# A change to a kernel

A Trainium2 kernel in raw Bass. Each change is traced through the code before it is run; then its result is given, and at the end why.

## The inputs

The reference program's inputs, by name, type and shape:

~~~text
x: float32 [32, 64, 512]
ctx_4096: float32 [32, 64, 512]
g_xattn: float32 [1]
g_ffn: float32 [1]
L0_xattn_Wq: float32 [32, 64]
L0_xattn_bq: float32 [32]
L0_xattn_Wk: float32 [32, 64]
L0_xattn_bk: float32 [32]
L0_xattn_Wv: float32 [64, 64]
L0_xattn_bv: float32 [64]
L0_xattn_gamma: float32 [1]
L0_ffn_w_gate: float32 [1376, 512]
L0_ffn_w_up: float32 [1376, 512]
L0_ffn_w_down: float32 [512, 1376]
L0_ffn_ri_in: int32 [512]
L0_ffn_ri_mid: int32 [1376]
~~~

## The kernel

This version passes the check below. Parts that the changes do not touch are left out, as marked.

~~~python
import math
from contextlib import ExitStack
import concourse.bass as bass
from concourse import mybir
ALU = mybir.AluOpType
ACT = mybir.ActivationFunctionType
AX_X = mybir.AxisListType.X
F32 = mybir.dt.float32
F16 = mybir.dt.float16
I32 = mybir.dt.int32
RMAX = bass.bass_isa.ReduceOp.max
P = 128
BLK = 16
# ... lines 14 to 18 left out
LN_P_SCALE = 10 * math.log(2)
MAX_SCALE = 256.0
EXPONENT = 0x7F800000
ROUND_INT = 1.5 * 2.0 ** 23
ROUND_FP8 = 1.5 * 2.0 ** 20
ROUND_FP8_LEAST = ROUND_FP8 * 2.0 ** -6
W_TOP = 16.0
MAG_SCALE = 2.0 ** 20 * (1 - 2.0 ** -8)
# ... lines 27 to 34 left out
    def step(self, ins):
        self.eng.wait_ge(self.sem, self.mark(ins))
# ... lines 37 to 40 left out
def flamingo_block(nc, x, ctx_in, w_gu_t, w_down_t, wq_t, wk_t, wv_t, cols, ri_in, ri_mid, out):
    TOK, N = x.shape
    HID = w_down_t.shape[0]
    CH = wv_t.shape[0]
    QK = wq_t.shape[1]
    TILES = TOK // P
    NT = N // P
    IT = -(-HID // P)
    NB, HB = N // BLK, HID // BLK
# ... lines 50 to 54 left out
    def rows(it):
        return min(P, HID - it * P)
# ... lines 57 to 61 left out
    with ctx:
        def sb(name, shape, dt=F32):
            return ctx.enter_context(nc.sbuf_tensor(name, shape, dt))
        def sem(name):
            return ctx.enter_context(nc.semaphore(name))
        PS = ctx.enter_context(nc.psum_tensor("PS", [P, 8, 512], F32))
# ... lines 68 to 70 left out
        WDG = sb("w_down", [P, IT * N])
        wd_hi = WDG[:, 0:IT * N // 2].bitcast(F16)
        wd_lo = WDG[:, IT * N // 2:IT * N].bitcast(F16)
        H = sb("H", [P, TILES * HID])
        XG = sb("XG", [P, NT * TOK])
        ident = sb("ident", [P, P])
        col = sb("col", [P, 8])
        idx_in = sb("idx_in", [P, NT], I32)
        idx_mid = sb("idx_mid", [P, IT], I32)
        wq2, wk2 = (XG[:, NT * TOK - 256 + 64 * i:NT * TOK - 192 + 64 * i] for i in range(2))
        wv2 = XG[:, NT * TOK - 128:NT * TOK]
        sc = sb("sc", [P, 32])
        T1, T1G, T1GBV, T2 = (sc[:, i:i + 1] for i in range(4))
        W_MAX, W_POW, W_UP, W_DOWN = (sc[:, 4 + 2 * i:6 + 2 * i] for i in range(4))
# ... lines 85 to 87 left out
        NEG_LEAST, ROUND = sc[:, 28:29], sc[:, 29:30]
        ln = sb("ln", [P, 7 * TILES])
        mv = ln[:, 5 * TILES:7 * TILES]
        var, rstd, nmr, ln_a, ln_b = (ln[:, i * TILES:(i + 1) * TILES] for i in range(5))
        a_max = sb("a_max", [P, TILES])
        xg = [sb(f"xg{i}", [P, N]) for i in range(2)]
        qa_all = sb("qa_all", [P, 3 * N])
        mixed = sb("mixed", [P, 2 * NT * P + 2 * 464])
# ... lines 96 to 102 left out
        WDR = XG[:, 0:NT * HID]
        NWB = IT * 2 * NB + NT * HB
        wsc = XG[:, NT * HID:NT * HID + 2 * NWB]
        ws, wr = wsc[:, 0:NWB], wsc[:, NWB:2 * NWB]
        assert NT * HID + 2 * NWB <= NT * TOK - 256
        X0 = (TILES * HID - TILES * N)
        X = H[:, X0:]
        h_at = 0
        def in_h(n):
            nonlocal h_at
            h_at += n
            assert h_at <= X0
            return H[:, h_at - n:h_at]
        qk_hl = [XG[:, (8 + i) * N:(9 + i) * N].bitcast(F16) for i in range(2)]
        p32 = [in_h(2 * N) for _ in range(2)]
        z0 = [in_h(N) for _ in range(2)]
        z = [in_h(N) for _ in range(2)]
        on = [in_h(N) for _ in range(2)]
        xts = [in_h(N) for _ in range(4)]
        p_hi = [in_h(N).bitcast(F16) for _ in range(4)]
        p_lo = [in_h(N).bitcast(F16) for _ in range(4)]
        assert h_at <= IT * 2 * N
        h_at = IT * 2 * N
        q_st = [in_h(N // 2).bitcast(F16) for _ in range(4)]
        k_st = [in_h(N // 2).bitcast(F16) for _ in range(4)]
        assert h_at == IT * 2 * N + 4 * N
        stats = in_h(TILES * 6)
        xn = [xg[i][:, :] for i in range(2)]
        ct = [cut(qa_all, N) for _ in range(2)]
        VW = NT * 2 * (CH + 1)
        v_hi = [cut(mixed, VW // 2 + 4).bitcast(F16) for _ in range(2)]
        v_lo = [cut(mixed, VW // 2 + 4).bitcast(F16) for _ in range(2)]
        nmx = cut(mixed, 4 * 2)
        nm16 = cut(mixed, 4 * 2).bitcast(F16)
        nm32 = cut(mixed, NT)
        inv_scale = cut(mixed, NT)
        rsum = cut(mixed, 4 * 2)
        ident16 = cut(mixed, P // 2).bitcast(F16)
        qa = [qa_all[:, i * N:(i + 1) * N] for i in range(3)]
        a_blk = sb("a_blk", [P, 4 * NB])
        at_hi = [mixed[:, i * NT * P // 2:(i + 1) * NT * P // 2].bitcast(F16) for i in range(2)]
        at_lo = [mixed[:, (2 + i) * NT * P // 2:(3 + i) * NT * P // 2].bitcast(F16) for i in range(2)]
        sg = [mixed[:, 2 * NT * P + 464 * i:2 * NT * P + 464 * (i + 1)] for i in range(2)]
        h_blk = sb("h_blk", [P, TILES * HB])
        h_top = sb("h_top", [P, TILES])
        rc_tmp = ln[:, 0:HB]
        hA = [XG[:, i * HID:(i + 1) * HID] for i in range(2)]
        ATW = IT * P
        ht_hi = [qa_all[:, i * ATW // 2:(i + 1) * ATW // 2].bitcast(F16) for i in range(2)]
        ht_lo = [mixed[:, i * ATW // 2:(i + 1) * ATW // 2].bitcast(F16) for i in range(2)]
        y_out = [GT[:, i * N:(i + 1) * N] for i in range(2)]
        OUT_N = SELECT // BLK
        NORMAL = HID - SELECT
        MG = PS[:, 3:6, :].rearrange("p b c -> p (b c)")
        o_q = MG[:, HID:HID + SELECT]
        o_r, o_m = MG[:, 0:SELECT], MG[:, SELECT:2 * SELECT]
        o_top, o_inv = MG[:, 2 * SELECT:2 * SELECT + OUT_N], MG[:, 2 * SELECT + OUT_N:2 * SELECT + 2 * OUT_N]
        o_t = XG[:, 2 * HID:2 * HID + SELECT]
        o_s, o_rs = (XG[:, 2 * HID + SELECT + i * OUT_N:2 * HID + SELECT + (i + 1) * OUT_N] for i in range(2))
        HT = PS[:, 0:3, :].rearrange("p b c -> p (b c)")
        RCP = (NT - 1) * TOK
        assert 2 * HID + SELECT + 2 * OUT_N <= RCP and HB <= P and HID + SELECT <= 3 * 512
        small_loaded = sem("small_loaded")
        x_loaded = sem("x_loaded")
        ident_zeroed = sem("ident_zeroed")
# ... lines 168 to 173 left out
        gu_staged = sem("gu_staged")
        w_scaled = sem("w_scaled")
        w_divided = sem("w_divided")
        w_rounded = sem("w_rounded")
# ... lines 178 to 180 left out
        down_staged = sem("down_staged")
        dve_steps = sem("dve_steps")
        w_max_rows = sem("w_max_rows")
        w_max_all = sem("w_max_all")
        w_power = sem("w_power")
        w_quantised = sem("w_quantised")
        w_back = sem("w_back")
        w_upper = sem("w_upper")
        w_lower = sem("w_lower")
# ... lines 190 to 194 left out
        bc = lambda ap, nb: ap.rearrange("p (b o) -> p b o", o=1).broadcast_to([ap.shape[0], nb, BLK])
        blk = lambda ap: ap.rearrange("p (b e) -> p b e", e=BLK)
# ... lines 197 to 205 left out
        constants_set = sem("constants_set")
# ... lines 207 to 283 left out
        def products_read(eng, ii, u):
            n = 3 * u + 2
            k = ii * 3 - 3 + n // 2 + 1
            since(eng, gate_up_done[n % 2], k)
        E = TILES // 2
# ... lines 289 to 294 stand in the diff
            sp.dma_start(idx_mid[:, :], ri_mid).then_inc(small_loaded, 16)
            sp.dma_start(col[:, :], cols).then_inc(small_loaded, 16)
            sp.wait_ge(zeros_set, 1)
            for h in range(2):
                lo, hi = h * CH, (h + 1) * CH
                sp.dma_start(wq2[lo:hi, h * QK:(h + 1) * QK], wq_t).then_inc(attn_weights_loaded, 16)
                sp.dma_start(wk2[lo:hi, h * QK:(h + 1) * QK], wk_t).then_inc(attn_weights_loaded, 16)
                sp.dma_start(wv2[lo:hi, lo:hi], wv_t).then_inc(attn_weights_loaded, 16)
            sp.wait_ge(gu_gathered, NT * 16)
            for t in range(TILES):
                sp.dma_start(X[:, t * N:(t + 1) * N], x[t * P:(t + 1) * P, :]).then_inc(x_loaded, 16)
            for it in range(IT):
                sp.wait_ge(w_quantised, NT + it + 1)
                sp.dma_start(wt_scratch[it * P:it * P + rows(it), :], wst[it][0:rows(it), :]).then_inc(gu_stored, 16)
# ... lines 309 to 314 left out
            def stack(ii, u, b):
# ... lines 316 to 320 left out
                qh, ql = (qk_hl[u][b * QK:(b + 1) * QK, i * N:(i + 1) * N] for i in range(2))
                kh, kl = (qk_hl[u][(2 + b) * QK:(3 + b) * QK, i * N:(i + 1) * N] for i in range(2))
                for dst, parts in ((q_st[n], (qh, qh, ql)), (k_st[n], (kh, kl, kh))):
                    for i, part in enumerate(parts):
                        sp.dma_start(dst[i * QK:(i + 1) * QK, :], part).then_inc(qk_stacked[n], 16)
# ... lines 326 to 359 left out
            sp.wait_ge(x1_stored, TILES * 16)
# ... lines 361 to 374 left out
            for i in range(4):
                sp.wait_ge(x1t_stored[i], TILES // 4 * 16)
            sp.wait_ge(x1_stored, TILES * 16)
        @block.gpsimd
        def _(pool):
# ... lines 380 to 385 left out
            nc.gpsimd.memset(ROUND, ROUND_INT)
            nc.gpsimd.memset(ident[:, :], 0.0).then_inc(ident_zeroed, 1)
            pool.wait_ge(ident_zeroed, 1)
            nc.gpsimd.affine_select(out=ident[:, :], in_=ident[:, :], compare_op=ALU.not_equal, fill=1.0, base=0,
                                    pattern=[[-1, P]], channel_multiplier=1).then_inc(ident_ready, 1)
            pool.wait_ge(small_loaded, 48)
            for it in range(IT):
                r = rows(it)
                pool.indirect_dma_start(WDG[0:r, it * N:(it + 1) * N], None, w_down_t,
                                        bass.IndirectOffsetOnAxis(ap=idx_mid[0:r, it:it + 1], axis=0)).then_inc(down_gathered, 16)
# ... lines 396 to 419 stand in the diff
            for it in range(IT):
                r = rows(it)
                pool.indirect_dma_start(WR[0:r, it * 2 * N:(it + 1) * 2 * N], None, wt_scratch,
                                        bass.IndirectOffsetOnAxis(ap=idx_mid[0:r, it:it + 1], axis=0)).then_inc(gu_regathered, 16)
            pool.wait_ge(ln_scales, 1)
            def p_lower(ii, n, half):
# ... lines 426 to 428 left out
                nc.gpsimd.tensor_tensor(p_lo[slot], p32[half], p_hi[slot], ALU.subtract).then_inc(p_lower_ready[half], 1)
            def split_max(ii, n):
# ... lines 431 to 436 left out
                nc.gpsimd.tensor_tensor(nm32, m, inv_scale, ALU.mult)
                nc.gpsimd.tensor_tensor(v[:, :, 0], m, inv_scale, ALU.mult).then_inc(max_upper_ready, 1)
                since(pool, max_upper_ready, g + 1)
                nc.gpsimd.tensor_tensor(v[:, :, 1], nm32, v[:, :, 0], ALU.subtract).then_inc(max_split, 1)
            def residual_base(ii, u):
                since(pool, z0_ready[u], ii + 1)
                since(pool, x1_ready[u], ii)
                nc.gpsimd.tensor_tensor(z[u], z0[u], X[:, bass.ds(ii * (2 * N) + u * N, N)],
                                        ALU.add).then_inc(z_ready[u], 1)
# ... lines 446 to 469 left out
            pool.wait_ge(x1_transposed, TILES)
# ... lines 471 to 475 left out
            def times_scale(ii, u):
                A = qa[0]
                since(pool, a_rounded[u], ii + 1)
                nc.gpsimd.tensor_tensor(blk(A), blk(A), bc(a_blk[:, u * NB:(u + 1) * NB], NB), ALU.mult).then_inc(a_rescaled[u], 1)
            def outliers_times_scale(tmp, done, count):
                o_res, o_s = tmp[:, 0:SELECT], tmp[:, 2 * SELECT:2 * SELECT + SELECT // BLK]
                nc.gpsimd.tensor_tensor(blk(o_res), blk(o_res), bc(o_s, SELECT // BLK), ALU.mult).then_inc(done, 1)
                since(pool, done, count)
            def add_outliers(ii, u):
# ... lines 485 to 488 left out
                nc.gpsimd.tensor_tensor(A[:, N - SELECT:N], A[:, N - SELECT:N], qa[1][:, 0:SELECT],
                                        ALU.add).then_inc(a_quantised[u], 1)
# ... lines 491 to 526 left out
            def final(ii, u):
                since(pool, y_scaled_ready, ii * 2 + u + 1)
                since(pool, x1_loaded[u], ii * 16 + 16)
                nc.gpsimd.tensor_tensor(xg[u][:, :], y_out[u], xg[u][:, :], ALU.add).then_inc(out_ready[u], 1)
            def down_pass(ii, ahead):
                for u in range(2):
# ... lines 533 to 536 left out
                    elif not (isinstance(ii, int) and ii == 0):
# ... lines 538 to 553 left out
        def _(pe):
            pe.wait_ge(ident_ready, 1)
            pe.wait_ge(down_gathered, IT * 16)
            for ot in range(NT):
                b = 1 + 3 * (ot % 2)
                if ot >= 2:
                    pe.wait_ge(down_staged, ot - 1)
                for it in range(IT):
                    r = rows(it)
                    last = nc.tensor.transpose(PS[:, b + it // 4, (it % 4) * P:(it % 4) * P + r],
                                               WDG[0:r, it * N + ot * P:it * N + (ot + 1) * P], ident[0:r, 0:r])
                last.then_inc(down_transposed, 1)
            pe.wait_ge(down_staged, NT)
            pe.wait_ge(gu_gathered, NT * 16)
            for it in range(IT):
                b = 2 * (it % 2)
                if it >= 2:
                    pe.wait_ge(gu_staged, it - 1)
                r = rows(it)
                for w in range(2):
                    for jt in range(NT):
# ... lines 575 to 591 stand in the diff
                    pe.wait_ge(gu_regathered, IT * 16)
                    pe.wait_ge(w_upper, n - 3)
                    pe.wait_ge(w_lower, n - 3)
                    r = rows(it)
                    for jt in range(NT):
                        c = it * 2 * N + w * N + jt * P
                        done = nc.tensor.transpose(PS[:, 2 + n % 4, jt * P:jt * P + r], WR[0:r, c:c + P], ident[0:r, 0:r])
                    done.then_inc(w_back, 1)
            pe.wait_ge(attn_weights_loaded, 6 * 16)
            pe.wait_ge(constants_set, 11)
            PR, RT = PS[:, 6, :], PS[:, 7, :]
            def project_q(ii, u):
# ... lines 604 to 606 left out
                nc.tensor.matmul(PR[0:2 * QK, :], wq2[:, :], xn[u], start=True, stop=True).then_inc(q_projected, 1)
            def project_k(ii, u):
                since(pe, ctx_loaded[u], ii * 16 + 16)
                nc.tensor.matmul(PR[2 * QK:4 * QK, :], wk2[:, :], ct[u], start=True, stop=True).then_inc(k_projected, 1)
# ... lines 611 to 618 left out
            def scores(ii, n, half):
# ... lines 620 to 624 left out
                for j in range(2):
                    nt = 2 * half + j
                    last = nc.tensor.matmul(PS[:, j, :], q_st[n][0:3 * QK, nt * P:(nt + 1) * P], k_st[n][0:3 * QK, :],
# ... lines 628 to 679 left out
            def attention_pass(ii, ahead):
                first = isinstance(ii, int) and ii == 0
                for n in range(4):
# ... lines 683 to 696 left out
                    if not (first and n == 0):
                        product_v(ipb, np_, 0)
                    if more1:
                        if b == 0 and not (first and n < 4):
# ... lines 701 to 709 left out
                    if b == 1:
                        if a1 <= ahead:
                            project_v(i1, u1, (i2, u2) if a2 <= ahead else (ii, u))
                        if not (first and u == 0):
                            out_transpose(ip, up, g + 2 if more1 else g + 1)
                    if not (first and n == 0):
# ... lines 716 to 719 left out
            def x1_transpose(t):
                pe.wait_ge(x1_normalised, t + 1)
                if t >= 2:
                    pe.wait_ge(x1_staged, t - 1)
                else:
                    pe.wait_ge(maxima_ready[1], 4 * PAIRS)
# ... lines 726 to 735 stand in the diff
            gate_up_weights_back(6, 9)
            project_k(0, 1)
            gate_up_weights_back(9, 12)
            project_v(0, 0, (0, 1))
            scores(0, 0, 0)
            gate_up_weights_back(12, 14)
            scores(0, 0, 1)
            gate_up_weights_back(14, 17)
            maxima_to_rows(0, 0, None)
            scores(0, 1, 0)
            gate_up_weights_back(17, 19)
            scores(0, 1, 1)
            gate_up_weights_back(19, 22)
            pe.wait_ge(w_upper, 3 * IT)
            pe.wait_ge(w_lower, 3 * IT)
# ... lines 751 to 757 left out
            for t in range(6, TILES):
                x1_transpose(t)
            pe.wait_ge(x1_staged, TILES)
            def gathered_back(ii, u):
                since(pe, gathered_out[u], ii)
                since(pe, a_exponents[u], ii)
                for jt in range(NT):
                    if isinstance(ii, int) and ii == 0:
                        pe.wait_ge(x_gathered[0], NT * 16)
                        tile = XG[:, jt * TOK + u * P:jt * TOK + (u + 1) * P]
                    else:
                        tile = xg[u][:, jt * P:(jt + 1) * P]
                    last = nc.tensor.transpose(PS[:, 4 + u, jt * P:(jt + 1) * P], tile, ident[:, :])
# ... lines 771 to 813 left out
            def h_transpose(ii, u):
# ... lines 815 to 822 left out
                for it in range(IT):
                    r = rows(it)
                    last = nc.tensor.transpose(PS[0:r, it // 4, (it % 4) * P:(it % 4 + 1) * P],
                                               hA[u][:, it * P:it * P + r], ident[:, :])
                last.then_inc(h_transposed[u], 1)
            def down(ii, u):
# ... lines 829 to 832 left out
                for it in range(IT):
                    r = rows(it)
                    for a, b in ((ht_hi, wd_hi), (ht_hi, wd_lo), (ht_lo, wd_hi)):
                        last = nc.tensor.matmul(PS[:, 6 + u, :], a[u][0:r, it * P:(it + 1) * P],
# ... lines 837 to 848 left out
        def _(act):
# ... lines 850 to 853 left out
            def down_weights_out(ot):
                b = 1 + 3 * (ot % 2)
                act.wait_ge(down_transposed, ot + 1)
                nc.scalar.copy(WDR[:, ot * HID:(ot + 1) * HID],
                               PS[:, b:b + 3, :].rearrange("p b c -> p (b c)")[:, 0:HID]).then_inc(down_staged, 1)
            def gate_up_weights_out(it):
                act.wait_ge(gu_transposed, it + 1)
                r = rows(it)
                b = 2 * (it % 2)
                nc.scalar.copy(wst[it][0:r, :].rearrange("p (w j) -> p w j", w=2),
                               PS[0:r, b:b + 2, :]).then_inc(gu_staged, 1)
# ... lines 865 to 871 stand in the diff
            round_w(1)
            out = 0
            for k in range(2, len(w_items)):
                while out < min(IT, 2 * k - 2):
# ... lines 876 to 887 stand in the diff
                    r = rows(it)
                    act.wait_ge(w_back, n + 1)
                    nc.scalar.activation(w_hi.rearrange("p (j w i) -> p j w i", j=NT, w=2)[:, :, w, it * P:it * P + r],
                                         PS[:, 2 + n % 4, :].rearrange("p (j i) -> p j i", j=NT)[:, :, 0:r], ACT.Identity,
                                         scale=W_UP[:, 0:1]).then_inc(w_upper, 1)
# ... lines 893 to 895 left out
            sqrt_var(1, 0, TILES)
            PR, RT = PS[:, 6, :], PS[:, 7, :]
            def normalise(ii, u):
                since(act, q_projected, ii * 2 + u - 1)
                t = ii * 2 + u
                nc.scalar.activation(xn[u], X[:, bass.ds(t * N, N)], ACT.Identity, scale=rstd[:, bass.ds(t, 1)],
                                     bias=nmr[:, bass.ds(t, 1)]).then_inc(xn_ready[u], 1)
            def residual_start(ii, u):
                since(act, ctx_loaded[u], ii * 16 + 16)
                since(act, z_ready[u], ii)
                nc.scalar.activation(z0[u], ct[u], ACT.Identity, scale=T1, bias=T1GBV).then_inc(z0_ready[u], 1)
# ... lines 907 to 909 left out
            def qk_upper(ii, u):
                since(act, k_projected, ii * 2 + u + 1)
                halves_free(ii, u)
                nc.scalar.activation(qk_hl[u][:, 0:N], PR, ACT.Identity, bias=col[:, 4:5]).then_inc(qk_upper_ready, 1)
            def v_upper(ii, u):
                since(act, v_projected, ii * 2 + u + 1)
                since(act, pv_done[1], ii * 4 - 4 + 2 * u + 2)
                nc.scalar.copy(v_hi[u][:, 0:NT * 2 * (CH + 1)].rearrange("p (m c) -> p m c", c=CH + 1)[:, :, 0:CH],
                               PR.rearrange("p (m c) -> p m c", c=CH)).then_inc(v_upper_ready, 1)
            def rows_out(ii, n):
                since(act, max_rows_made, ii * 4 + n + 1)
                since(act, scores_t_ready[1], ii * 4 + n - 3)
                r = slice(3 * QK, 3 * QK + 2)
                nc.scalar.copy(q_st[n][r, :], RT[r, :]).then_inc(max_rows_stacked, 1)
            def exp(ii, n, half):
# ... lines 925 to 927 left out
                nc.scalar.activation(p32[half], PS[:, 2:4, :].rearrange("p b c -> p (b c)"), ACT.Exp).then_inc(exp_ready[half], 1)
# ... lines 929 to 961 left out
            def x1_out(t):
                act.wait_ge(x1_transposed, t + 1)
                if t >= 4:
                    act.wait_ge(x1t_stored[t % 4], t // 4 * 16)
                nc.scalar.copy(xts[t % 4], PS[:, t % 2, :]).then_inc(x1_staged, 1)
            act.wait_ge(constants_set, 11)
            act.wait_ge(ln_scales, 1)
# ... lines 969 to 978 stand in the diff
            v_upper(0, 0)
            gate_up_weights_upper(12, 17)
            rows_out(0, 0)
            gate_up_weights_upper(17, 22)
            residual_start(0, 0)
# ... lines 984 to 986 left out
            sqrt_var(3, E, TILES)
            for t in range(E, TILES):
                x1_out(t)
            def a_hi(ii, u):
                since(act, a_transposed[u], ii + 1)
                products_read(act, ii, u)
                nc.scalar.copy(at_hi[u][:, :], PS[:, 6 + u, :]).then_inc(a_upper[u], 1)
            def silu(ii, n):
# ... lines 995 to 998 left out
                nc.scalar.activation(sg[slot][:, 0:w_n], PS[:, slot, 0:w_n], ACT.Silu,
                                     scale=A_OUT).then_inc(silu_done[slot], 1)
            def round_constant(dst, src):
                return nc.scalar.activation(dst, src, ACT.Relu, scale=ROUND_FP8, bias=NEG_LEAST)
# ... lines 1003 to 1021 left out
            def h_magnitude(ii, u):
# ... lines 1023 to 1028 left out
                nc.scalar.activation(MG[:, 0:HID], H[:, bass.ds(t * HID, HID)], ACT.Abs,
                                     scale=MAG_SCALE).then_inc(h_magnitudes, 1)
            def h_hi(ii, u):
                since(act, h_transposed[u], ii + 1)
                since(act, y_done[u], ii)
                FULL, r = HID // P * P, rows(IT - 1)
                nc.scalar.copy(ht_hi[u][:, 0:FULL], HT[:, 0:FULL])
                nc.scalar.copy(ht_hi[u][0:r, FULL:FULL + P], HT[0:r, FULL:FULL + P]).then_inc(h_upper[u], 1)
            def y_scaled(ii, u):
                since(act, y_done[u], ii + 1)
                since(act, out_ready[u], ii)
                nc.scalar.activation(y_out[u], PS[:, 6 + u, :], ACT.Identity, scale=H_OUT).then_inc(y_scaled_ready, 1)
            def down_pass(ii, ahead):
                for u in range(2):
# ... lines 1043 to 1046 left out
                    elif not (isinstance(ii, int) and ii == 0):
# ... lines 1048 to 1054 left out
            h_hi(0, 0)
            h_magnitude(1, 0)
            passes_ahead(act, down_pass)
            y_scaled(PAIRS - 1, 1)
        @block.vector
        def _(dve):
# ... lines 1061 to 1067 stand in the diff
                    if k < NT:
                        dve.wait_ge(down_staged, k + 1)
# ... lines 1070 to 1079 stand in the diff
                    dve.wait_ge(dve_steps, scaled)
                    nc.vector.reciprocal(wr[0:r, b0:b0 + nb], s_k).then_inc(w_scaled, 1)
            dve.wait_ge(zeros_set, 1)
            nc.vector.reduce_max(W_MAX[:, 0:1], ws[:, 0:W1], AX_X)
            nc.vector.reduce_max(W_MAX[:, 1:2], ws[:, W1:NWB], AX_X).then_inc(w_max_rows, 1)
            dve.wait_ge(x_loaded, TILES * 16)
# ... lines 1086 to 1102 stand in the diff
                    r = rows(it)
                    dve.wait_ge(w_upper, n + 1)
                    v = lambda a: a.rearrange("p (j w i) -> p j w i", j=NT, w=2)[:, :, w, it * P:it * P + r]
                    stt(v(w_lo), PS[:, 2 + n % 4, :].rearrange("p (j i) -> p j i", j=NT)[:, :, 0:r], W_UP[:, 0:1],
                        v(w_hi), ALU.mult, ALU.subtract).then_inc(w_lower, 1)
            dve.wait_ge(tanh_done, 1)
            wv.step(tt(T1G, T1, col[:, 0:1], ALU.mult))
            wv.step(tt(T1GBV, T1G, col[:, 3:4], ALU.mult))
            def layernorm_scales(k, lo, hi):
                for t in range(lo, hi):
                    last = nc.vector.bn_aggr(mv[:, 2 * t:2 * t + 2], stats[:, 6 * t:6 * t + 6])
                wv.step(last)
                m3 = mv[:, 2 * lo:2 * hi].rearrange("p (t s) -> p t s", s=2)
                v, a, b, r = var[:, lo:hi], ln_a[:, lo:hi], ln_b[:, lo:hi], rstd[:, lo:hi]
                ts(v, m3[:, :, 1], LN_EPS, None, ALU.add).then_inc(ln_var, 1)
                dve.wait_ge(ln_var, k)
                dve.wait_ge(ln_root, k)
                wv.step(nc.vector.reciprocal(r, a))
                wv.step(tt(b, r, r, ALU.mult))
                wv.step(tt(b, b, v, ALU.mult))
                wv.step(ts(b, b, -0.5, 1.5, ALU.mult, ALU.add))
                wv.step(tt(r, r, b, ALU.mult))
                stt(nmr[:, lo:hi], m3[:, :, 0], -1.0, r, ALU.mult, ALU.mult).then_inc(ln_scales, 1)
                dve.wait_ge(ln_scales, k)
            layernorm_scales(1, 0, TILES)
            PR, RT = PS[:, 6, :], PS[:, 7, :]
            def qk_lower(ii, u):
                since(dve, qk_upper_ready, ii * 2 + u + 1)
                stt(qk_hl[u][:, N:2 * N], PR, col[:, 4:5], qk_hl[u][:, 0:N], ALU.add,
                    ALU.subtract).then_inc(qk_lower_ready, 1)
            def v_lower(ii, u):
                since(dve, v_upper_ready, ii * 2 + u + 1)
                v = lambda a: a[:, 0:NT * 2 * (CH + 1)].rearrange("p (m c) -> p m c", c=CH + 1)[:, :, 0:CH]
                tt(v(v_lo[u]), PR.rearrange("p (m c) -> p m c", c=CH), v(v_hi[u]), ALU.subtract).then_inc(v_lower_ready, 1)
            def row_max(ii, n, half):
# ... lines 1138 to 1141 left out
                nc.vector.tensor_reduce(nmx[:, c:c + 2], PS[:, 0:2, :], AX_X, ALU.max, negate=True).then_inc(maxima_ready[half], 1)
            def batch_out(ii, n):
# ... lines 1144 to 1148 left out
                nc.vector.reciprocal(rs, o[:, :, CH:CH + 1]).then_inc(sums_inverted, 1)
# ... lines 1150 to 1152 left out
            def residual(ii, u):
# ... lines 1154 to 1156 left out
                stt(X[:, bass.ds(t * N, N)], RT, T1G, z[u], ALU.mult, ALU.add).then_inc(x1_ready[u], 1)
            def p_lower(ii, n, half):
# ... lines 1159 to 1162 left out
                tt(p_lo[slot], p32[half], p_hi[slot], ALU.subtract).then_inc(p_lower_ready[half], 1)
# ... lines 1164 to 1166 left out
            def attention_pass(ii, ahead):
                first = isinstance(ii, int) and ii == 0
                for n in range(4):
# ... lines 1170 to 1178 left out
                    stats_now = b == 0 and not (first)
# ... lines 1180 to 1183 left out
                    if not (first and n == 0):
                        p_lower(*((ii, n - 1) if n else (ii - 1, 3)), 1)
                    if not (first and n < 2):
# ... lines 1187 to 1193 left out
                    if b == 1:
                        if a1 <= ahead:
                            v_lower(i1, u1)
                        if not (first and u == 0):
                            residual(ip, up)
                    if ahead == 0:
                        if n == 0:
                            layernorm_scales(2, 0, E)
                        if n == 1:
                            dve.wait_ge(q_projected, TILES)
# ... lines 1204 to 1209 left out
            def normalise_x1(t):
                if t >= 2:
                    dve.wait_ge(x1_transposed, t - 1)
                    dve.wait_ge(x1_max_taken, t - 1)
                ts(xn[t % 2], X[:, t * N:(t + 1) * N], rstd[:, t:t + 1], nmr[:, t:t + 1],
                   ALU.mult, ALU.add).then_inc(x1_normalised, 1)
            def max_x1(t):
# ... lines 1217 to 1225 stand in the diff
            v_lower(0, 0)
            row_max(0, 0, 0)
            gate_up_weights_lower(12, 14)
            row_max(0, 0, 1)
            gate_up_weights_lower(14, 17)
            row_max(0, 1, 0)
            gate_up_weights_lower(17, 19)
            row_max(0, 1, 1)
            gate_up_weights_lower(19, 22)
# ... lines 1235 to 1245 left out
            for t in range(TILES - 2, TILES):
                last = nc.vector.bn_stats(stats[:, 6 * t:6 * t + 6], X[:, t * N:(t + 1) * N])
            wv.step(last)
            max_x1(6)
            max_x1(7)
            layernorm_scales(3, E, TILES)
            normalise_x1(E)
            for t in range(E + 1, TILES):
                normalise_x1(t)
                max_x1(t - 1)
            max_x1(TILES - 1)
            dve.wait_ge(x1_max_taken, TILES)
            nc.vector.reduce_max(sc[:, 25:26], a_max[:, :], AX_X).then_inc(a_max_rows, 1)
            dve.wait_ge(a_max_all, 1)
            wv.step(ts(A_G, A_MAX, 1.0 / (FP8_MAX * 6.0), SCALE_FLOOR, ALU.mult, ALU.max))
            wv.step(nc.vector.reciprocal(A_RG, A_G))
            wv.step(ts(A_C1, A_RG, 1.0 / FP8_MAX, None, ALU.mult))
            tt(A_OUT, A_G, W_DOWN[:, 0:1], ALU.mult).then_inc(a_scale_ready, 1)
            dve.wait_ge(a_scale_ready, 1)
            OB_N = SELECT // BLK
            CHAIN2 = 11
            def left_over(t, r, tmp, rounded, count):
                tt(tmp[:, 0:SELECT], t, r, ALU.subtract).then_inc(rounded, 1)
                dve.wait_ge(rounded, count)
            def second_quantisation(ch, s, tmp, done):
# ... lines 1271 to 1299 left out
                tt(o_res, o_res, o_m, ALU.subtract).then_inc(done, 1)
            CHAIN1 = 5
            def scale_x(ii, u):
# ... lines 1303 to 1316 left out
                ts(m.bitcast(I32), t.bitcast(I32), EXPONENT, None, ALU.bitwise_and).then_inc(a_exponents[u], 1)
# ... lines 1318 to 1332 left out
            def a_lower(ii, u):
                since(dve, a_upper[u], ii + 1)
                products_read(dve, ii, u)
                tt(at_lo[u][:, :], PS[:, 6 + u, :], at_hi[u][:, :], ALU.subtract).then_inc(a_lower_ready[u], 1)
# ... lines 1337 to 1355 left out
            def hidden_reciprocals(ii, u, ch):
# ... lines 1357 to 1362 left out
                ts(hr, rc_tmp, FP8_MAX, None, ALU.mult).then_inc(h_inverted, 1)
# ... lines 1364 to 1384 left out
            for i in range(4):
                dve.wait_ge(x1t_stored[i], TILES // 4 * 16)
            dve.wait_ge(x1_stored, TILES * 16)
            passes_ahead(dve, gate_up_pass)
            ch = hidden_max(PAIRS - 1, 1)
            dve.wait_ge(h_top_ready, TILES)
            nc.vector.reduce_max(sc[:, 26:27], h_top[:, :], AX_X).then_inc(h_max_rows, 1)
            hidden_reciprocals(PAIRS - 1, 1, ch)
            dve.wait_ge(h_inverted, TILES)
# ... lines 1394 to 1400 left out
            ts(rcp[:, 0:1, :], rcp[:, 0:1, :], H_LIM, None, ALU.min).then_inc(h_scales, 1)
            dve.wait_ge(h_scales, 1)
            tt(blk(H[:, 0:HID]), blk(H[:, 0:HID]), bc(XG[:, RCP:RCP + HB], HB), ALU.mult).then_inc(h_divided[0], 1)
            ts(rcp[:, 1:TILES, :], rcp[:, 1:TILES, :], H_LIM, None, ALU.min).then_inc(h_scales, 1)
# ... lines 1405 to 1407 left out
            ts(h_blk[:, :], h_blk[:, :], H_C1, SCALE_FLOOR, ALU.mult, ALU.max).then_inc(h_scales, 1)
# ... lines 1409 to 1422 left out
            def round_outliers(ii, u):
# ... lines 1424 to 1444 left out
                tt(A[:, NORMAL:HID], o_q, o_t, ALU.add).then_inc(h_outliers[u], 1)
# ... lines 1446 to 1474 left out
def kernel(x, ctx_4096, g_xattn, g_ffn, L0_xattn_Wq, L0_xattn_bq, L0_xattn_Wk, L0_xattn_bk, L0_xattn_Wv,
# ... lines 1476 to 1479 left out
    B, C, N = x.shape
    HID = L0_ffn_w_down.shape[1]
    IT = -(-HID // P)
# ... lines 1483 to 1511 left out
~~~

## The check

Each version is built for the chip and then run in the instruction-level simulator with its race detector on. The run must end, and the outputs must be finite and agree with the reference within bounds. A version can fail by a data race, a semaphore race, a deadlock, NaN or inf, wrong values, a read of memory that it has not written, or a refusal by the build. The simulator fills memory that was never written with NaN and refuses most reads of bytes that still belong to an earlier tile.

## Change 1, to the kernel above

~~~diff
--- before.py
+++ after.py
@@ -289,6 +289,10 @@
         W1 = IT * 2 * NB
         w_items = [(WDR[:, ot * HID:(ot + 1) * HID], P, W1 + ot * HB, HB) for ot in range(NT)] + \
                   [(wst[it][0:rows(it), :], rows(it), it * 2 * NB, 2 * NB) for it in range(IT)]
+        def rounded_w(k):
+            w, r, b0, nb = w_items[k]
+            b, n = (4, 3) if k < NT else (4 + 2 * (k % 2), 2)
+            return PS[0:r, b:b + n, :].rearrange("p b c -> p (b c)")[:, 0:nb * BLK]
         @block.sync
         def _(sp):
             sp.dma_start(idx_in[:, :], ri_in).then_inc(small_loaded, 16)
@@ -396,24 +400,32 @@
             for jt in range(NT):
                 pool.indirect_dma_start(GT[:, jt * GU:(jt + 1) * GU], None, w_gu_t,
                                         bass.IndirectOffsetOnAxis(ap=idx_in[:, jt:jt + 1], axis=0)).then_inc(gu_gathered, 16)
-            nc.gpsimd.memset(inv_scale, 1.0 / MAX_SCALE)
-            nc.gpsimd.memset(ident16, 0.0).then_inc(ident_zeroed, 1)
-            pool.wait_ge(ident_zeroed, 2)
-            nc.gpsimd.affine_select(out=ident16, in_=ident16, compare_op=ALU.not_equal, fill=1.0, base=0,
-                                    pattern=[[-1, P]], channel_multiplier=1).then_inc(constants_set, 1)
-            pool.wait_ge(constants_set, 1)
-            for n in range(4):
-                nc.gpsimd.memset(k_st[n][3 * QK:3 * QK + 3, :], MAX_SCALE).then_inc(constants_set, 1)
-                pool.wait_ge(constants_set, 2 * n + 2)
-                nc.gpsimd.memset(q_st[n][3 * QK:3 * QK + 3, :], LN_P_SCALE / MAX_SCALE).then_inc(constants_set, 1)
-                pool.wait_ge(constants_set, 2 * n + 3)
-            for u in range(2):
-                nc.gpsimd.memset(v_hi[u], 1.0)
-                nc.gpsimd.memset(v_lo[u], 0.0).then_inc(constants_set, 1)
-                pool.wait_ge(constants_set, u + 10)
+            def attention_constants(k):
+                if k == 0:
+                    nc.gpsimd.memset(inv_scale, 1.0 / MAX_SCALE)
+                    nc.gpsimd.memset(ident16, 0.0).then_inc(ident_zeroed, 1)
+                    pool.wait_ge(ident_zeroed, 2)
+                    nc.gpsimd.affine_select(out=ident16, in_=ident16, compare_op=ALU.not_equal, fill=1.0, base=0,
+                                            pattern=[[-1, P]], channel_multiplier=1).then_inc(constants_set, 1)
+                    pool.wait_ge(constants_set, 1)
+                elif k < 9:
+                    n = (k - 1) // 2
+                    if k % 2 == 1:
+                        nc.gpsimd.memset(k_st[n][3 * QK:3 * QK + 3, :], MAX_SCALE).then_inc(constants_set, 1)
+                    else:
+                        nc.gpsimd.memset(q_st[n][3 * QK:3 * QK + 3, :], LN_P_SCALE / MAX_SCALE).then_inc(constants_set, 1)
+                    pool.wait_ge(constants_set, k + 1)
+                else:
+                    u = k - 9
+                    nc.gpsimd.memset(v_hi[u], 1.0)
+                    nc.gpsimd.memset(v_lo[u], 0.0).then_inc(constants_set, 1)
+                    pool.wait_ge(constants_set, u + 10)
             for k, (w, r, b0, nb) in enumerate(w_items):
                 pool.wait_ge(w_scaled, k + 1)
                 nc.gpsimd.tensor_tensor(blk(w), blk(w), bc(wr[0:r, b0:b0 + nb], nb), ALU.mult).then_inc(w_divided, 1)
+                if k >= NT:
+                    pool.wait_ge(w_divided, k + 1)
+                    attention_constants(k - NT)
             pool.wait_ge(w_max_rows, 1)
             nc.gpsimd.partition_all_reduce(W_POW, W_MAX, P, RMAX).then_inc(w_max_all, 1)
             pool.wait_ge(gu_stored, 16 * IT)
@@ -575,17 +587,18 @@
                         c = jt * GU + w * HID + it * P
                         last = nc.tensor.transpose(PS[0:r, b + w, jt * P:(jt + 1) * P], GT[:, c:c + r], ident[:, :])
                 last.then_inc(gu_transposed, 1)
-            pe.wait_ge(gu_staged, IT)
-            pe.wait_ge(w_quantised, NT)
-            for it in range(IT):
-                r = rows(it)
-                if it >= 4:
-                    pe.wait_ge(w_upper, it - 3)
-                    pe.wait_ge(w_lower, it - 3)
-                for ot in range(NT):
-                    last = nc.tensor.transpose(PS[0:r, 2 + it % 4, ot * P:(ot + 1) * P],
-                                               WDR[:, ot * HID + it * P:ot * HID + it * P + r], ident[:, :])
-                last.then_inc(w_back, 1)
+            def down_weights_back(first, last):
+                for it in range(first, last):
+                    r = rows(it)
+                    pe.wait_ge(gu_staged, IT)
+                    pe.wait_ge(w_quantised, NT + IT)
+                    if it >= 4:
+                        pe.wait_ge(w_upper, it - 3)
+                        pe.wait_ge(w_lower, it - 3)
+                    for ot in range(NT):
+                        last_t = nc.tensor.transpose(PS[0:r, 2 + it % 4, ot * P:(ot + 1) * P],
+                                                     WDR[:, ot * HID + it * P:ot * HID + it * P + r], ident[:, :])
+                    last_t.then_inc(w_back, 1)
             def gate_up_weights_back(first, last):
                 for n in range(IT + first, IT + last):
                     it, w = divmod(n - IT, 2)
@@ -726,10 +739,11 @@
                 for nt in range(NT):
                     last = nc.tensor.transpose(PS[:, t % 2, nt * P:(nt + 1) * P], xn[t % 2][:, nt * P:(nt + 1) * P], ident[:, :])
                 last.then_inc(x1_transposed, 1)
+            down_weights_back(0, 4)
             project_q(0, 0)
-            gate_up_weights_back(0, 3)
             project_k(0, 0)
-            gate_up_weights_back(3, 6)
+            down_weights_back(4, IT)
+            gate_up_weights_back(0, 6)
             pe.wait_ge(qk_upper_ready, 1)
             pe.wait_ge(qk_lower_ready, 1)
             project_q(0, 1)
@@ -865,7 +879,11 @@
             def round_w(k):
                 w, r, b0, nb = w_items[k]
                 act.wait_ge(w_divided, k + 1)
-                nc.scalar.activation(w, w, ACT.Identity, bias=ROUND[0:r, :]).then_inc(w_rounded, 1)
+                act.wait_ge(down_staged, NT)
+                free = k if k < NT else max(NT, k - 1)
+                if free > 0:
+                    act.wait_ge(w_quantised, free)
+                nc.scalar.activation(rounded_w(k), w, ACT.Identity, bias=ROUND[0:r, :]).then_inc(w_rounded, 1)
             for ot in range(NT):
                 down_weights_out(ot)
             round_w(0)
@@ -876,12 +894,13 @@
                     gate_up_weights_out(out)
                     out += 1
                 round_w(k)
-            act.wait_ge(w_power, 1)
-            for it in range(IT):
-                r = rows(it)
-                act.wait_ge(w_back, it + 1)
-                nc.scalar.activation(wd_hi[0:r, it * N:(it + 1) * N], PS[0:r, 2 + it % 4, :], ACT.Identity,
-                                     scale=W_UP[0:r, 1:2]).then_inc(w_upper, 1)
+            def down_weights_upper():
+                act.wait_ge(w_power, 1)
+                for it in range(IT):
+                    r = rows(it)
+                    act.wait_ge(w_back, it + 1)
+                    nc.scalar.activation(wd_hi[0:r, it * N:(it + 1) * N], PS[0:r, 2 + it % 4, :], ACT.Identity,
+                                         scale=W_UP[0:r, 1:2]).then_inc(w_upper, 1)
             def gate_up_weights_upper(first, last):
                 for n in range(IT + first, IT + last):
                     it, w = divmod(n - IT, 2)
@@ -969,10 +988,10 @@
             act.wait_ge(x_loaded, TILES * 16)
             normalise(0, 0)
             normalise(0, 1)
-            gate_up_weights_upper(0, 3)
             qk_upper(0, 0)
             normalise(1, 0)
-            gate_up_weights_upper(3, 6)
+            down_weights_upper()
+            gate_up_weights_upper(0, 6)
             gate_up_weights_upper(6, 9)
             qk_upper(0, 1)
             gate_up_weights_upper(9, 12)
@@ -1061,7 +1080,7 @@
             ts, tt, stt = nc.vector.tensor_scalar, nc.vector.tensor_tensor, nc.vector.scalar_tensor_tensor
             wv = Chain(dve, dve_steps, 0, 0)
             wv.step(nc.vector.memset(ws, 0.0))
-            for k in range(len(w_items) + 3):
+            for k in range(len(w_items) + 2):
                 if k < len(w_items):
                     w, r, b0, nb = w_items[k]
                     s_k = ws[0:r, b0:b0 + nb]
@@ -1070,10 +1089,10 @@
                     else:
                         dve.wait_ge(gu_staged, k - NT + 1)
                     reduced = wv.mark(nc.vector.tensor_reduce(s_k, blk(w), AX_X, ALU.max, apply_absolute_value=True))
-                if k >= 3:
-                    w0, r0, b00, nb0 = w_items[k - 3]
-                    dve.wait_ge(w_rounded, k - 2)
-                    stt(blk(w0), blk(w0), -ROUND_INT, bc(ws[0:r0, b00:b00 + nb0], nb0), ALU.add, ALU.mult).then_inc(w_quantised, 1)
+                if k >= 2:
+                    w0, r0, b00, nb0 = w_items[k - 2]
+                    dve.wait_ge(w_rounded, k - 1)
+                    stt(blk(w0), blk(rounded_w(k - 2)), -ROUND_INT, bc(ws[0:r0, b00:b00 + nb0], nb0), ALU.add, ALU.mult).then_inc(w_quantised, 1)
                 if k < len(w_items):
                     dve.wait_ge(dve_steps, reduced)
                     scaled = wv.mark(ts(s_k, s_k, 1.0 / INT4_MAX, SCALE_FLOOR, ALU.mult, ALU.max))
@@ -1086,17 +1105,12 @@
             for t in range(TILES):
                 last = nc.vector.bn_stats(stats[:, 6 * t:6 * t + 6], X[:, t * N:(t + 1) * N])
             wv.step(last)
-            dve.wait_ge(w_max_all, 1)
-            wv.step(ts(W_POW.bitcast(I32), W_POW.bitcast(I32), EXPONENT, None, ALU.bitwise_and))
-            wv.step(nc.vector.reciprocal(W_UP, W_POW))
-            wv.step(ts(W_DOWN, W_POW, 1.0 / W_TOP, None, ALU.mult))
-            ts(W_UP, W_UP, W_TOP, None, ALU.mult).then_inc(w_power, 1)
-            dve.wait_ge(w_power, 1)
-            for it in range(IT):
-                r = rows(it)
-                dve.wait_ge(w_upper, it + 1)
-                stt(wd_lo[0:r, it * N:(it + 1) * N], PS[0:r, 2 + it % 4, :], W_UP[0:r, 1:2],
-                    wd_hi[0:r, it * N:(it + 1) * N], ALU.mult, ALU.subtract).then_inc(w_lower, 1)
+            def down_weights_lower():
+                for it in range(IT):
+                    r = rows(it)
+                    dve.wait_ge(w_upper, it + 1)
+                    stt(wd_lo[0:r, it * N:(it + 1) * N], PS[0:r, 2 + it % 4, :], W_UP[0:r, 1:2],
+                        wd_hi[0:r, it * N:(it + 1) * N], ALU.mult, ALU.subtract).then_inc(w_lower, 1)
             def gate_up_weights_lower(first, last):
                 for n in range(IT + first, IT + last):
                     it, w = divmod(n - IT, 2)
@@ -1217,9 +1231,15 @@
                 dve.wait_ge(x1_normalised, t + 1)
                 nc.vector.tensor_reduce(a_max[:, t:t + 1], xn[t % 2], AX_X, ALU.max,
                                         apply_absolute_value=True).then_inc(x1_max_taken, 1)
-            gate_up_weights_lower(0, 3)
             qk_lower(0, 0)
-            gate_up_weights_lower(3, 6)
+            dve.wait_ge(w_max_all, 1)
+            wv.step(ts(W_POW.bitcast(I32), W_POW.bitcast(I32), EXPONENT, None, ALU.bitwise_and))
+            wv.step(nc.vector.reciprocal(W_UP, W_POW))
+            wv.step(ts(W_DOWN, W_POW, 1.0 / W_TOP, None, ALU.mult))
+            ts(W_UP, W_UP, W_TOP, None, ALU.mult).then_inc(w_power, 1)
+            dve.wait_ge(w_power, 1)
+            down_weights_lower()
+            gate_up_weights_lower(0, 6)
             gate_up_weights_lower(6, 9)
             qk_lower(0, 1)
             gate_up_weights_lower(9, 12)
~~~

### Trace

1. The diff, hunk by hunk.
 - `rounded_w(k)`: a view of PSUM banks 4-6 (k < NT), or of 4-5 / 6-7 by parity.
 - Pool: the attention constants (`inv_scale`, `ident16`, `k_st`, `q_st`, `v_hi`, `v_lo`) are set one per division; semaphores `constants_set`, `w_divided`, `ident_zeroed`.
 - PE: `down_weights_back(first, last)`, banks 2-5, reading `WDR`; its wait on `w_quantised` becomes NT + IT.
 - PE call order: tiles 0-3, then `project_q(0, 0)`, `project_k(0, 0)`, tiles 4..IT-1, then gate-up 0-5.
 - ACT: `round_w` writes PSUM, with new waits on `down_staged` and `w_quantised`.
 - ACT: `down_weights_upper` becomes a function, called after `qk_upper(0, 0)` and `normalise(1, 0)`.
 - DVE: the quantise lag goes from 3 to 2 and reads PSUM.
 - DVE: the `W_POW`/`W_UP` chain and `down_weights_lower` move after `qk_lower(0, 0)`.

2. Sizes. `PR` is one 512-column bank and takes N columns, so N = 512 and NT = 4. `gate_up_weights_back(19, 22)` ends at 2·IT, so IT = 11 and 1280 < HID <= 1408. `max_x1(6)`, `max_x1(7)` before `normalise_x1(E)`, and the later loop starting at `max_x1(E)`, give E = 8, so TILES = 16 and TOK = 2048. `XG` has NT·TOK = 8192 fp32 columns. There are 15 items.

3. Does `rounded_w` fit and is it legal? For k < 4 it is HB·16 = HID <= 1408 columns in three banks. Otherwise it is 1024 columns in two. ACT writes fp32 to PSUM and DVE reads one PSUM input, with `ws` in SBUF. The Trainium skill's PSUM page allows both. Closed.

4. Can ACT overwrite a rounded item early? k = 1 waits `w_quantised` 1, and k = 3 waits 3. k = 4 and k = 5 wait `max(NT, k - 1)` = 4, after all down items. k = 6 reuses banks 4-5 and waits 5, which includes item 4. k = 14 waits 13, which includes item 12. The down transposes also used banks 4-6, and `act.wait_ge(down_staged, NT)` covers them. Gate-up transposes use banks 0-3. No bank is shared.

5. Does the lag of 2 close a cycle? `round_w(1)` needs item 0 quantised, in DVE trip 2, which needs `down_staged` 3 and `w_rounded` 1: both already issued. `round_w(3)` needs item 2, trip 4, which needs `gu_staged` 1; ACT has already put out 4 gate-up tiles (`2 * k - 2`). `round_w(14)` needs item 12, trip 14, which needs `gu_staged` 11, all out. Trips 15 and 16 finish items 13 and 14. The count reaches 15 = NT + IT. No cycle.

6. Pool constants. k - NT runs 0..10: call 0 gives 1, calls 1-8 give 2..9, calls 9 and 10 give 10 and 11. The waits k + 1 and u + 10 match, and PE's and ACT's waits for 11 are met after the last division. Those divisions depend on PE's gate-up transposes, which stand before PE's wait. The added wait on `w_divided` only holds Pool's own queue. Closed. Where `wst` lies is left out and is not guessed at.

7. PE banks. `down_weights_back(0, 4)` writes banks 2-5 after `w_quantised` 15, so DVE has read every rounded item. `project_q` and `project_k` into bank 6 follow on the same PE queue. Closed.

8. Waits after the move. ACT's `qk_upper(0, 0)` needs `k_projected` 1, issued by PE before tile 4. `normalise(1, 0)` needs `q_projected` 1. `down_weights_upper` needs `w_power`, which DVE sets after `qk_lower(0, 0)` and `w_max_all`; the latter comes from Pool after `w_max_rows`, set earlier. PE's tile 4 needs `w_upper` 1 and `w_lower` 1, which need only `w_back` 1. No deadlock.

9. What does the new early `qk_upper(0, 0)` write? Is `WDR` still needed there? `WDR = XG[:, 0:NT * HID]` ends past column 5120. `qk_hl` is `XG[:, (8 + i) * N:(9 + i) * N]`, so `qk_hl[0]` is `XG` columns 4096-4607, inside `WDR`. As fp16, `[:, 0:N]` (upper) is columns 4096-4351 and `[:, N:2 * N]` (lower) is 4352-4607.

10. Which `WDR` tiles are hit? Column ot·HID + it·128 onward holds tile (ot, it).
 - With HID = 1376, ot = 3 starts at 4128; columns 4128-4607 are offsets 0-479, tiles it = 0..3, read by the first call. Columns 4096-4127 are ot = 2, offsets 1344-1375, tile it = 10, not yet read.
 - With HID = 1408, columns 4096-4223 are ot = 2, offsets 1280-1407: the whole of tile 10.
 - With HID <= 1360, the end of `qk_hl[0]` is ot = 3 offset 4608 - 3·HID >= 528, past 512, so tile 4 is hit by the lower half.
 No multiple of 16 in the range escapes, as 3·HID = 4096 has no whole solution; above it tile 10 is hit, below it tile 4.

11. Is the destroyed tile read afterwards? `down_weights_back(4, IT)` reads `WDR[:, ot * HID + it * P:...]` for tiles 4 to 10 after `project_k(0, 0)`. Tile 4 waits `w_lower` 1, issued by DVE after `qk_lower(0, 0)`; tile 10 waits `w_upper` 7 and `w_lower` 7. In the old code PE read all 11 tiles before `project_q`, and ACT waited for each `w_back` before `qk_upper`.

12. Is it a race? `qk_upper_ready` is awaited by `qk_lower`, then `w_power` by ACT, then `w_upper` by PE. The upper write is therefore ordered before the reads of tiles 4 to 10. The lower write stands before `w_lower` on DVE's queue, which the Trainium skill calls strict FIFO. So PE reads, in order, the wrong contents: fp16 q/k pairs taken as fp32 weights. The bytes are written, so no uninitialised read.

13. Effect. These words pass through `W_UP` into `wd_hi` and `wd_lo` and enter every down matmul. For fp16 values of moderate size the pair reads as a finite fp32. A value large enough could overflow fp16 in `wd_hi` and give inf, which depends on the data.

14. Other moves: `qk_upper(0, 1)` writes 4608-5119 after `down_weights_upper` on ACT, so all tiles are read by then. The `wv.step` chain stays in emission order.

15. Weighing: the PSUM staging, constants and waits hold. The overwritten `WDR` columns are met on every schedule, since the waits force the projection halves in before the late tiles are read. The forecast is wrong down-projection weights and hence wrong outputs, with inf as a lesser possibility and a reported race as a smaller one.

Verdict before the run: it gives wrong values (chance of passing: 4 in 100).

### Result

The version produced NaN or inf.

~~~text
NonfiniteError: w_down has 19 nonfinite elements, 0.03865559895833333%
~~~

## Trying a fix

Steps 9 to 12 found it. The nonfinite `w_down` elements are 19 of 49152, which is 96 rows of 512 columns: the last tile with HID = 1376. That is step 10's tile 10, whose `ot` = 2 columns 4096-4127 `qk_upper(0, 0)` overwrites.

~~~diff
--- before.py
+++ after.py
@@ -989,7 +989,7 @@
             normalise(0, 0)
             normalise(0, 1)
-            qk_upper(0, 0)
             normalise(1, 0)
             down_weights_upper()
+            qk_upper(0, 0)
             gate_up_weights_upper(0, 6)
             gate_up_weights_upper(6, 9)
@@ -1232,5 +1232,4 @@
                 nc.vector.tensor_reduce(a_max[:, t:t + 1], xn[t % 2], AX_X, ALU.max,
                                         apply_absolute_value=True).then_inc(x1_max_taken, 1)
-            qk_lower(0, 0)
             dve.wait_ge(w_max_all, 1)
             wv.step(ts(W_POW.bitcast(I32), W_POW.bitcast(I32), EXPONENT, None, ALU.bitwise_and))
@@ -1240,4 +1239,5 @@
             dve.wait_ge(w_power, 1)
             down_weights_lower()
+            qk_lower(0, 0)
             gate_up_weights_lower(0, 6)
             gate_up_weights_lower(6, 9)
~~~

ACT waits for `w_back` 11 before `qk_upper(0, 0)`, so every `WDR` tile is read before either half is written. PE keeps its early projections in bank 6 and waits for `qk_upper_ready` only after gate-up 0-5. The down weights need nothing from the q/k halves, and DVE follows ACT's order, so no cycle forms. The remaining risk is a fault in the PSUM staging or the moved constants that the first error hid. Chance of passing: 88 in 100.

The patched version passed the check.

The run confirms that the nonfinite `w_down` elements go once both projection halves are written after the last `WDR` read. The patched version was not run on a chip. The patch cures the fault and keeps PE's early projections. It gives up converting the first q/k halves on ACT and DVE before `w_max_all` and the down weights. Placing `qk_hl` on bytes outside `WDR` would keep that overlap, but needs free columns.

## Why change 1 failed

Bytes may pass from one view to another only if, for each byte, the last read that needs the first view's value comes before the first write through the second. The `WDR` and `qk_hl` lines put both in `XG`. Before the change PE read all IT tiles before `project_q`, and ACT waited for every `w_back` of the down weights before `qk_upper(0, 0)`; either order was enough to keep them apart, and the change removed both. On a chip, semaphores would enforce the failing version's order too, so the weights would be spoiled there as well (not run).

The trace in hindsight. Steps 9 to 12 reached the cause, and the HID = 1376 case of step 10 names the tile that the message reports. Step 13 named the symptom that came: "A value large enough could overflow fp16 in `wd_hi` and give inf, which depends on the data." Step 15 and the verdict nevertheless chose wrong values, and step 15 made inf "a lesser possibility" without working out the exponents.

The five exponent bits of an fp16 become the top five of fp32's eight, so a high half of magnitude 4 to 8 reads as an fp32 between 2^9 and 2^17. `scale=W_UP[0:r, 1:2]`, with `W_UP` sixteen over the power, raises it further for small weights, and `wd_hi` is `bitcast(F16)`. With 32 columns × 128 partitions = 4096 spoiled words, a few overflows were likely. The ACT write to `wd_hi` is likely the first nonfinite one; the message does not say whether `wd_hi` or `wd_lo` holds the 19. NaN or inf is a failure in its own right, and here it was the one reported.

Step 13 also says that the words "enter every down matmul". At HID 1376 they stand only in tile 10's rows 64–95, in the ot = 2 columns, so each `down` call meets them only at it = 10. The lower half falls on ot = 3 tiles already read. Step 14 says that `qk_upper(0, 1)` writes 4608-5119; it writes 4608–4863, and `qk_lower(0, 1)` writes the rest, after `down_weights_lower` on DVE, so the step's conclusion holds. The patched version passed, so no second fault stood behind this one in the check.

To carry over. When a change moves the last reads of a buffer past another phase, list every view of the same bytes that the phase writes. If bytes of one dtype are then read as another, work out the exponents through the scale and the narrow output before choosing wrong values over inf.
